# A change to a kernel

A Trainium2 kernel in raw Bass. Each change is traced through the code before it is run; then its result is given, and at the end why.

## The inputs

The reference program's inputs, by name, type and shape:

~~~text
x: float32 [2048, 64]
adj: int32 [2048, 2048]
L0_gnn_W: float32 [64, 64]
L0_gnn_a: float32 [128, 1]
L1_gnn_W: float32 [64, 64]
L1_gnn_a: float32 [128, 1]
L2_gnn_W: float32 [2, 64, 64]
L2_gnn_lin_w: float32 [2, 128, 32]
L2_gnn_lin_b: float32 [2, 32]
L2_gnn_attn: float32 [2, 32, 1]
L2_gnn_mlp_w: float32 [192, 64]
L2_gnn_mlp_b: float32 [64]
L3_gnn_w_k: float32 [64, 8]
L3_gnn_w_q: float32 [64, 8]
~~~

## The kernel

This version passes the check below. Parts that the changes do not touch are left out, as marked.

~~~python
import math
from contextlib import ExitStack
import concourse.bass as bass
from concourse import mybir
P = 128
N = 2048
F = 64
NB = N // P
CH = 1024
NCH = N // CH
CB = CH // P
HB = CB // 2
BANK = 512
U = 4
GAT = 4
# ... lines 16 to 24 left out
FIX = GAT
# ... lines 26 to 31 left out
CONST = {}
_at = 0
for _name, _width in (("ident", P), ("center", P), ("half", 2), ("lwT", 2 * P), ("atv", 2), ("lbv", 2),
                      ("av", GAT * 2), ("pick", 2), ("wt", GAT * 2 * (F + 2)), ("win", WIN), ("wTt", GAT * P)):
# ... lines 36 to 39 left out
LATE = {"mw": (0, 3 * P), "wkq": (3 * P, 4 * EMB), "mb": (3 * P + 4 * EMB, 1),
        "restore": (3 * P + 4 * EMB + 1, P)}
LATE_WIDTH = 4 * P + 4 * EMB + 1
def program(nc, xT_d, cst_d, late_d, adjT_d, out_d):
# ... lines 44 to 47 left out
    with ctx:
# ... lines 49 to 52 left out
        def sem(name):
            return ctx.enter_context(nc.semaphore(name))
# ... lines 55 to 67 left out
        def const(name):
            if name in LATE:
                at, width = LATE[name]
                return late[:, at:at + width]
            at, width = CONST[name]
            return cst[:, at:at + width]
        ident, center, pick = const("ident"), const("center"), const("pick")
        wt = const("wt").rearrange("p (l k) -> p l k", l=GAT)
        wt4 = const("wt").rearrange("p (l h f) -> p l h f", l=GAT, h=2)
        half = const("half")
# ... lines 78 to 80 left out
        wTt = const("wTt")[0:F].rearrange("p (l k) -> p l k", l=GAT)
        av = const("av")[0:F].rearrange("p (l t) -> p l t", l=GAT)
# ... lines 83 to 95 left out
        hq = sb("hq", [P, NCH, BANK])
# ... lines 97 to 107 left out
        sq = sb("sq", [P, NCH, BANK])
# ... lines 109 to 125 left out
        nvs = sb("nvs", [P, GAT])
        nvb = sb("nvb", [P, GAT])
# ... lines 128 to 131 left out
        ff = sb("ff", [P, NB])
# ... lines 133 to 143 left out
        sT = sq[:, 1, :]
        seed = sb("seed", [P, 2])
        cg = h0
        Y = [t[:] for t in Wh]
        recB = [hq[:, c, :] for c in range(NCH)]
        z = [sS[:], sq[:, 0, :]]
        X = [ps(f"X{k}", [P, CH]) for k in range(2)]
        PROD = [ps(f"PROD{k}", [P, BANK]) for k in range(2)]
        S = ps("S", [P, BANK])
        M = ps("M", [P, BANK])
        EA = [M, S]
        EB = PROD
# ... lines 156 to 172 left out
        d_psum = sem("d_psum")
        sq_ready = sem("sq_ready")
        g_ready = sem("g_ready")
        h_ready = sem("h_ready")
        var_psum = sem("var_psum")
# ... lines 178 to 214 left out
        rec_ready = sem("rec_ready")
        rec_psum = sem("rec_psum")
        om_ready = sem("om_ready")
        t_ready = sem("t_ready")
        rp_ready = sem("rp_ready")
        e_ready = sem("e_ready")
        mlp_psum = sem("mlp_psum")
        c2_psum = sem("c2_psum")
        cg_ready = sem("cg_ready")
        sq2_ready = sem("sq2_ready")
# ... lines 225 to 230 stand in the diff
        top_scores = sem("top_scores")
        top_read = sem("top_read")
        part_scores = sem("part_scores")
        part_read = sem("part_read")
        m3_ready = sem("m3_ready")
        mrow_psum = sem("mrow_psum")
        mrow_ready = sem("mrow_ready")
        s_ready = sem("s_ready")
        a_masked = sem("a_masked")
        a_ready = sem("a_ready")
# ... lines 241 to 252 left out
        PART = [M, S, PROD[1]]
# ... lines 254 to 260 left out
        def back(n):
            return PROD[0][:] if n == 0 else (X[0][:, BANK:CH], M[:])[n % 2]
# ... lines 263 to 277 left out
        def blocks(c, hh):
            return slice(CB * c + HB * hh, CB * c + HB * (hh + 1))
        def bank(c, hh):
            return (EA, EB)[hh][c]
        def shift_bank(l, q):
            if l == 0 and q >= 2:
                return (PROD[1], M)[q - 2][:]
            return X[q // 2][:, (q % 2) * BANK:(q % 2 + 1) * BANK]
        def row_bank(n, hh):
            if n < NCH:
                return bank(n % 2, hh)
            return (X[1][:, 0:BANK] if n % 2 == 0 else M, EB[n % 2])[hh]
        def slot(n):
            return stage[:, SLOT_OF[n], :] if SLOT_OF[n] < 8 else aB[:, CH:N].bitcast(i32)
        def uses(n):
            return sum(1 for m in range(n + 1) if SLOT_OF[m] == SLOT_OF[n])
        def by_dve(n):
            return n < NB and n % 3 == 0
        def copies_by_dve(n):
            return sum(1 for m in range(n + 1) if by_dve(m))
        def copies_by_act(n):
# ... lines 299 to 304 stand in the diff
            return slice(F * hh, F * (hh + 1))
        def cols(c):
            return slice(c * CH, (c + 1) * CH)
        def half_cols(c, hh):
            return slice(c * CH + hh * BANK, c * CH + (hh + 1) * BANK)
        @block.sync
        def _(sp):
            sp.dma_start(cst[:, 0:FIRST], cst_d[:, 0:FIRST]).then_inc(ld_c, 16)
            sp.dma_start(x[:], xT_d.rearrange("c p n -> p c n")).then_inc(ld_x, 16)
            for n in range(NCH * NB):
# ... lines 315 to 329 left out
        def _(pool):
# ... lines 331 to 341 left out
            def inverse_root(dst, src):
                n_root[0] += 1
                pool.wait_ge(var_ready, n_root[0])
                pool.tensor_tensor(dst, src, mhalf[:], ALU.pow).then_inc(r_ready, 1)
            def below_one(c):
                pool.tensor_scalar(xq[:, c, :], x[:, c, :], -1.0, None, ALU.add).then_inc(xq_ready, 1)
            def mix_terms(c):
                pool.wait_ge(h0_ready, c + 1)
                pool.tensor_scalar(xq[:, c, :], h0[:, c, :], SLOPE, -(1 - SLOPE), ALU.mult, ALU.add).then_inc(xq_ready, 1)
# ... lines 351 to 357 left out
                below_one(c)
            for lf in (1, 2):
                for c in range(NCH):
                    inverse_root(part_of(rr, c), part_of(var, c))
                    if lf == 1:
                        pool.wait_ge(x_new, c + 1)
                        below_one(c)
            for c in range(NCH):
                mix_terms(c)
            pool.wait_ge(reachsq_ready, 1)
# ... lines 368 to 380 stand in the diff
                act.activation(row3[:], EB[n % 2][:].bitcast(bf16)[0:PARTS, :], ACT.Copy).then_inc(wrow_ready, 1)
            def w_broadcast(n):
                c = n % 2
                act.wait_ge(wB_psum, n + 1)
                for hh in range(2):
                    act.activation(wB[:, half_cols(c, hh)], row_bank(n, hh)[:], ACT.Copy).then_inc(wB_ready, 1)
            def shift_rows(l, lo, hi):
                act.wait_ge(nv_param, 1 + l // 3)
                for q in range(lo, hi):
                    act.wait_ge(nv_psum, 4 * l + q + 1)
                    act.activation(aB[:, q * BANK:(q + 1) * BANK], shift_bank(l, q),
                                   ACT.Identity, bias=nvb[:, l:l + 1], scale=nvs[:, l:l + 1]).then_inc(nv_ready, 1)
# ... lines 393 to 402 left out
            def sum_copy(l, c):
                act.wait_ge(p_free, (NCH * l + c + 1) * NB // 2)
                act.activation(sS[:], S[:], ACT.Copy).then_inc(s_copied, 1)
                act.wait_ge(prod_done, NCH * l + c + 1)
                act.activation(pS, PROD[c][:], ACT.Copy).then_inc(p_copied, 1)
            def elu_exp(l, c):
# ... lines 409 to 414 left out
                elif n == 7:
                    act.wait_ge(mlp_psum, 1)
                if l < 2:
                    ins = act.activation(eo, om, ACT.Exp)
                else:
                    ins = act.activation(eo, om, ACT.Exp, bias=lnS[:, 0:1])
                ins.then_inc(e_ready, 1)
            def feature_squares():
                act.wait_ge(h0_ready, NCH)
                act.activation(g[:].rearrange("p c n -> p (c n)"), Wh[0][:].rearrange("p b f -> p (b f)"),
# ... lines 425 to 437 stand in the diff
                b, part = n % NB, cols(n // NB)
                act.wait_ge(adj_ready, n + 1)
                act.activation(adj[:, b, part], nadj[:, b, part], ACT.Identity, bias=1.0,
                               saturate=False).then_inc(adj8_act, 1)
            adjacency8(1)
            adjacency8(2)
            w_row(0)
            w_broadcast(0)
            adjacency8(4)
            adjacency8(5)
# ... lines 448 to 452 left out
            for l in range(GAT):
# ... lines 454 to 473 left out
                for k in range(NB):
# ... lines 475 to 481 left out
                    if k == 11 and l == 3:
                        square(2 * GAT - 2)
# ... lines 484 to 493 left out
            def max_rows(c):
                act.wait_ge(mrow_psum, c + 1)
                act.activation(KQ[KPAD:KROWS, c, 0, :], PROD[1][:].bitcast(bf16)[KPAD:KROWS, :], ACT.Copy).then_inc(mrow_ready, 1)
# ... lines 497 to 499 left out
            def totals_copy(c):
                act.wait_ge(q_psum, c + 1)
                if c:
                    act.wait_ge(rowsum_psum, c)
                act.activation(sT, PROD[c][:], ACT.Copy).then_inc(rowsum_ready, 1)
            def reciprocal_copy(c):
                act.wait_ge(rowrec_psum, c + 1)
                act.activation(recB[c], (M, X[0])[c][:, 0:BANK], ACT.Copy).then_inc(recB_ready, 1)
            def turned(n):
                act.wait_ge(zT_psum, n + 1)
                q, c = n // NCH, n % NCH
                new = Y[q % 2][:, CB * c:CB * (c + 1), :].rearrange("p (h b) f -> p b h f", h=2)
                act.activation(new, back(n).rearrange("p (b h f) -> p b h f", b=HB, h=2),
                               ACT.Copy).then_inc(y_ready, 1)
# ... lines 514 to 520 stand in the diff
                if k == LOW_AT + 2:
                    max_rows(1)
            for k in range(NB):
                attention(NB + k)
                if k == 2:
                    totals_copy(0)
                if k == 8:
                    reciprocal_copy(0)
                if k == 14:
                    turned(0)
            totals_copy(1)
# ... lines 532 to 535 left out
        def _(pe):
            pe.wait_ge(consts, N_C)
            pe.wait_ge(ld_c, 16)
            for l in range(2):
# ... lines 540 to 542 left out
                last = pe.matmul(X[0][:, 8 + l:9 + l], lbv[:, l:l + 1].broadcast_to([32, P]), atv[:, l:l + 1],
                                 start=True, stop=True)
            last.then_inc(pe_prep, 1)
            def repeat(bank_of, count):
                for _ in range(count):
                    pe.matmul(bank_of[:, 0:BANK], bigI[:], nadj[:, 0, 0:BANK], start=True, stop=True)
            def centre(n):
                out = EB[n % 2][:]
                if n < 2:
                    pe.matmul(out, center, x[:, n, :], start=True, stop=True).then_inc(d_psum, 1)
                elif n % 2 == 0:
                    pe.wait_ge(p_copied, n - 1)
                    pe.wait_ge(x_new, n - 1)
                    pe.matmul(out, center, x[:, 0, :], start=True, stop=True).then_inc(d_psum, 1)
                else:
                    pe.wait_ge(rp_ready, n - 1)
                    pe.matmul(out, center, rp, start=False, stop=False)
                    pe.wait_ge(e_ready, n - 1)
                    pe.matmul(out, center, eo, start=False, stop=True).then_inc(d_psum, 1)
            def centre_old(n):
                pe.wait_ge(p_copied, n - 1)
                pe.wait_ge(xq_ready, n - 1)
                pe.matmul(EB[n % 2][:], center, xq[:, n % 2, :], start=True, stop=False)
            def column_sums(out, c, at):
                for bb in range(HB):
                    last = pe.matmul(out[:, at + 2 * bb:at + 2 * bb + 2], sq[:, c, bb * P:(bb + 1) * P], half,
                                     start=True, stop=True)
                return last
            def variances(n):
                pe.wait_ge(sq_ready, n + 1)
                column_sums(sums_of(n), n % 2, 300).then_inc(var_psum, 1)
            def features(n):
                lf, c = n // 2, n % 2
                src = g if lf < 3 else h1
                if lf < 3:
                    pe.wait_ge(g_ready, n + 1)
                    pe.wait_ge(var_ready, n + 1)
                else:
                    pe.wait_ge(h_ready, c + 1)
                width = 2 * (F + 2)
                for bb in range(HB):
                    last = pe.matmul(bank(c, bb // 2)[:, (bb % 2) * width:(bb % 2 + 1) * width],
                                     src[:, c, bb * P:(bb + 1) * P], wt[:, lf, :], start=True, stop=True)
                last.then_inc(wh_psum, 1)
            def w_rows(n):
                c = n % 2
                pe.wait_ge(w3_ready, n + 1)
                for b in range(CB):
                    last = pe.transpose(EB[c][:].bitcast(bf16)[0:PARTS, b * P:(b + 1) * P], w3[:, CB * c + b, :], identb[:])
# ... lines 592 to 598 left out
            def root_broadcast(c):
                pe.wait_ge(wB_ready, 2 * (4 + c + 1))
                for b in range(CB):
                    hh, bb = b // HB, b % HB
                    col = rr[:, CB * c + b:CB * c + b + 1].broadcast_to([P, F])
                    last = pe.matmul(EB[c][feat(hh), bb * P:(bb + 1) * P], col, ident, start=True, stop=True)
                last.then_inc(rb_psum, 1)
            def reach_row():
                pe.wait_ge(vext_ready, 1)
                pe.wait_ge(p_copied, 5)
                pe.transpose(PROD[0][0:2, 0:P], vext[:], ident).then_inc(vrow_psum, 1)
            def reach_spread():
                pe.wait_ge(diag_ready, 1)
                pe.matmul(PROD[0][:, 0:2], onef2[:], diag2[:], start=True, stop=True).then_inc(range_psum, 1)
            def early_levels(l, lo, hi):
                pe.wait_ge(level_ready, 2 * l)
                pe.wait_ge(wh_ready, 2 * (2 * l + 1))
                for jb in range(lo, hi):
                    for q in range(4):
                        pe.matmul(M[WIN * q:WIN * (q + 1), :], level[:, jb, :],
                                  adj[:, jb, q * BANK:(q + 1) * BANK], start=jb == 0, stop=False)
            def top_levels(l):
                pe.wait_ge(level_ready, 2 * l + 1)
                pe.wait_ge(wB_ready, 2 * (2 * l + 1))
                for jb in range(CB if l else 0, NB):
                    if l == 0:
                        chunk_levels(0, jb)
                        continue
                    for q in range(4):
                        last = pe.matmul(M[WIN * q:WIN * (q + 1), :], level[:, jb, :],
                                         adj[:, jb, q * BANK:(q + 1) * BANK], start=jb == 0, stop=jb == NB - 1)
# ... lines 630 to 633 left out
                elif l:
                    repeat(X[0], 4)
                else:
                    for hh in range(2):
                        repeat(X[1][:, hh * BANK:(hh + 1) * BANK], 1)
                shift_products(l, 0, 4 if l else 2)
            def chunk_levels(c, jb):
                if by_dve(NB * c + jb):
                    pe.wait_ge(adj8_dve, copies_by_dve(NB * c + jb))
                else:
                    pe.wait_ge(adj8_act, copies_by_act(NB * c + jb))
                for q in range(2 * c, 2 * c + 2):
                    last = pe.matmul(M[WIN * q:WIN * (q + 1), :], level[:, jb, :],
                                     adj[:, jb, q * BANK:(q + 1) * BANK], start=jb == 0, stop=jb == NB - 1)
                if jb == NB - 1:
                    last.then_inc(top_psum, 1)
            def shift_products(l, lo, hi):
# ... lines 651 to 653 left out
                for q in range(lo, hi):
                    rows = slice(WIN * q, WIN * (q + 1))
# ... lines 656 to 664 left out
            def products(l, c, k):
                t = NB * (NCH * l + c) + k
                pe.wait_ge(p_ready, t + 1)
                for hh in range(2):
                    last = pe.matmul(PROD[c][feat(hh), :], Wh[l % 2][:, k, :], prob[:, t % U, hh * BANK:(hh + 1) * BANK],
# ... lines 670 to 674 left out
            def sums(l, c, k):
# ... lines 676 to 683 left out
                for strip in range(4):
                    tile, hh = t - 1 + strip // 2, strip % 2
                    src = acc[c] if tile == t - 1 and k - 1 in added(c_all) else prob[:, tile % U, :]
                    last = pe.matmul(S[32 * strip:32 * strip + 32, :], onesf[:, 0:32],
                                     src[:, hh * BANK:(hh + 1) * BANK], start=k == first_sum(c_all),
                                     stop=k == NB - 1)
                last.then_inc(p_free, 1)
            def total(l, c):
                pe.wait_ge(s_copied, NCH * l + c + 1)
                for bb in range(HB):
                    last = pe.matmul(EA[c][:, 2 * bb:2 * bb + 2], sS[:, bb * P:(bb + 1) * P], pick, start=True, stop=True)
                last.then_inc(sum_psum, 1)
            def reciprocal_rows(l, c):
                pe.wait_ge(rec_ready, NCH * l + c + 1)
                for bb in range(HB):
                    for hh in range(2):
                        col = rec8[:, 2 * bb + hh:2 * bb + hh + 1].broadcast_to([P, F])
                        last = pe.matmul(EA[c][feat(hh), bb * P:(bb + 1) * P], col, ident, start=True, stop=True)
                last.then_inc(rec_psum, 1)
            def mlp(c):
                n = NCH * 3 + c
                pe.wait_ge(ld_late, 16)
                pe.wait_ge(p_copied, n + 1)
                for k, src in enumerate((h0, h1)):
                    pe.matmul(EB[c][:], mw[:, k, :], src[:, c, :], start=k == 0, stop=False)
                pe.wait_ge(t_ready, n + 1)
                pe.matmul(EB[c][:], mw[:, 2, :], tb, start=False, stop=False)
                pe.wait_ge(e_ready, n + 1)
                pe.matmul(EB[c][:], mw[:, 2, :], eo, start=False, stop=True).then_inc(mlp_psum, 1)
            def centre_mlp(c):
                pe.wait_ge(x_new, 2 * 2 + c + 1)
# ... lines 715 to 721 stand in the diff
                pe.wait_ge(sq2_ready, c + 1)
                column_sums(EB[c], c, 0)
                for bb in range(HB):
                    last = pe.matmul(EB[c][:, 16 + bb * 4 * EMB:16 + (bb + 1) * 4 * EMB],
                                     cg[:, c, bb * P:(bb + 1) * P], wkq, start=True, stop=True)
                last.then_inc(kq_psum, 1)
            def first_turn(c):
                for bb in range(HB):
                    last = pe.transpose(M[:, bb * P:(bb + 1) * P], cg[:, c, bb * P:(bb + 1) * P], ident)
                last.then_inc(y0_psum, 1)
            def key_rows(c):
                pe.wait_ge(kst_ready, c + 1)
                for t, st in ((1, Qst), (0, Kst)):
                    for b in range(CB):
                        last = pe.transpose(bank(c, t)[:].bitcast(bf16)[0:KROWS, b * P:(b + 1) * P], st[:, b, :], identb[:])
# ... lines 737 to 743 left out
            for l in range(GAT):
# ... lines 745 to 750 left out
            pe.matmul(X[1][:, 0:FIX], onesf[0:F, 0:1].broadcast_to([F, P]), wsq[:], start=True,
# ... lines 752 to 757 left out
            for l in range(GAT):
# ... lines 759 to 761 left out
                repeat(M, 17 if l else 8)
# ... lines 763 to 768 left out
                for c in range(NCH):
                    for p in range(NB // 2):
# ... lines 771 to 780 left out
                        if l == 0 and c == 0:
# ... lines 782 to 789 left out
                            for jb in range(4 + k if p else 2, 6 + k if p < 6 else 0):
                                chunk_levels(1, jb)
# ... lines 792 to 826 left out
                        else:
# ... lines 828 to 831 left out
                            if p == 5:
                                variances(6)
                                centre_again(0)
                            if p == 6:
                                keys(0)
                if l == 3:
                    repeat(X[0], 2)
# ... lines 839 to 841 left out
                if l < 2:
# ... lines 843 to 850 left out
                    repeat(X[0], 2)
                if l == 2:
# ... lines 853 to 856 left out
                    repeat(X[0], 4)
            def key_block(c, t, b, side=slice(0, P)):
                return slice(0, KPAD), c, t, slice(b * P + side.start, b * P + side.stop)
            def top_score(s):
                cs, b = s // CB, s % CB
                if s >= 2:
                    pe.wait_ge(top_read, s - 1)
                for hh in range(2):
                    last = pe.matmul(X[s % 2][:, hh * BANK:(hh + 1) * BANK], KQ[key_block(0, 0, b)],
                                     KQ[0:KPAD, cs, 1, hh * BANK:(hh + 1) * BANK], start=True, stop=True)
                last.then_inc(top_scores, 1)
            def part_score(h):
                b, q = h // 4, h % 4
                if h >= 3:
                    pe.wait_ge(part_read, h - 2)
                for side in range(2):
                    last = pe.matmul(PART[h % 3][feat(side), :], KQ[key_block(1, 0, b, feat(side))],
                                     KQ[0:KPAD, q // 2, 1, (q % 2) * BANK:(q % 2 + 1) * BANK], start=True, stop=True)
                last.then_inc(part_scores, 1)
            def max_rows(c):
                pe.wait_ge(m3_ready, c + 1)
# ... lines 878 to 896 stand in the diff
                                         KQ[0:KROWS, jb // CB, 1, (jb % CB) * P + F * side:(jb % CB) * P + F * (side + 1)],
                                         KQ[0:KROWS, c, 0, hh * BANK:(hh + 1) * BANK], start=not by_product(s), stop=True,
                                         skip_group_check=True)
                last.then_inc(s_ready, 1)
            def propagate(out, c, src, jb):
                for hh in range(2):
                    last = pe.matmul(out[feat(hh), :], src[:, jb, :], kept(c, jb)[:, hh * BANK:(hh + 1) * BANK],
                                     start=jb == 0, stop=jb == NB - 1)
                return last
            def absorb(s):
# ... lines 907 to 909 left out
                last = propagate(PROD[s // NB], s // NB, Y[1], s % NB)
                if s % NB == NB - 1:
                    last.then_inc(q_psum, 1)
            def row_totals(c):
                pe.wait_ge(rowsum_ready, c + 1)
                for bb in range(HB):
                    last = pe.matmul((M, X[0])[c][:, 2 * bb:2 * bb + 2], sT[:, bb * P:(bb + 1) * P],
                                     ident[:, F - 1::F], start=True, stop=True)
                last.then_inc(rowsum_psum, 1)
            def spread_totals(c):
                pe.wait_ge(rowrec_ready, c + 1)
                for b in range(CB):
                    hh, bb = b % 2, b // 2
                    col = rec8[:, b:b + 1].broadcast_to([P, F])
                    last = pe.matmul((M, X[0])[c][feat(hh), bb * P:(bb + 1) * P], col, ident, start=True, stop=True)
                last.then_inc(rowrec_psum, 1)
            def turn(n):
# ... lines 927 to 929 left out
                for bb in range(HB):
                    rows = z[n % 2][:, bb * P:(bb + 1) * P]
                    if n < NCH:
                        last = pe.matmul(back(n)[:, bb * P:(bb + 1) * P], rows, restore, start=True, stop=True)
                    else:
                        last = pe.transpose(back(n)[:, bb * P:(bb + 1) * P], rows, ident)
                last.then_inc(zT_psum, 1)
                if n < NCH:
                    if n:
                        pe.wait_ge(x_restored, n)
                    pe.matmul(S[:], restore, z[n], start=True, stop=True).then_inc(restored_psum, 1)
            key_rows(0)
            mlp(1)
            pe.wait_ge(kT_ready, 2)
# ... lines 944 to 969 stand in the diff
                if s + 2 < 2 * NB:
                    score(s + 2)
                for h in range(EARLY + A_ROUND * s, min(EARLY + A_ROUND * (s + 1), 4 * CB)):
                    part_score(h)
                if s == LOW_AT + 1:
                    max_rows(1)
                if s:
                    absorb(s - 1)
                if s == NB + 4:
                    row_totals(0)
# ... lines 980 to 984 left out
            for q in range(1, 4):
                for c in range(NCH):
                    n = NCH * q + c
                    for jb in range(NB):
                        if c == 0 and jb == 0:
# ... lines 990 to 992 left out
                        if c == 0 and jb == CB:
                            pe.wait_ge(y_ready, n)
                        if c == 1 and jb == 0:
                            pe.wait_ge(z_ready, n - 2)
                        last = propagate(PROD[c] if q % 2 == 0 else X[1][:, c * BANK:(c + 1) * BANK], c, Y[(q + 1) % 2], jb)
                        if q == 1 and c == 0:
                            if jb == 1:
                                row_totals(1)
                            if jb == 3:
                                spread_totals(1)
                        if jb == (6 if q == 1 else 3) and n - 1 < 3 * NCH and (c == 0):
                            turn(n - 1)
                        if jb == 4 and c == 1 and q < 3:
# ... lines 1006 to 1008 left out
        def _(dve):
            steps = [0]
            def link(ins):
                steps[0] += 1
                ins.then_inc(dve_step, 1)
                dve.wait_ge(dve_step, steps[0])
            def signal(ins, s, value):
                ins.then_inc(s, 1)
                dve.wait_ge(s, value)
            def bcast(t, n):
                return t.unsqueeze(2).broadcast_to([P, t.shape[1], n])
            def split(src, dst):
                link(dve.tensor_copy(dst[0], src))
                link(dve.tensor_tensor(r1[:], src, dst[0], ALU.subtract))
                link(dve.tensor_copy(dst[1], r1[:]))
# ... lines 1024 to 1030 stand in the diff
                dve.wait_ge(var_psum, n + 1)
                dve.tensor_scalar(var[:, CB * c:CB * (c + 1)].rearrange("p (h b) -> p h b", h=2),
                                  sums_of(n)[:, 300:300 + CB].rearrange("p (b h) -> p h b", h=2), 1.0 / F, 1e-5,
                                  ALU.mult, ALU.add).then_inc(var_ready, 1)
            def quarter(t, c, i):
                return t[:, CB * c:CB * (c + 1)].rearrange("p (h i b) -> p h i b", h=2, i=2)[:, :, i, :]
            def feature_block(n, i):
                return bank(n % 2, i)[:, 0:4 * (F + 2)].rearrange("p (b h f) -> p h b f", b=2, h=2)
            def features(n):
                lf, c = n // 2, n % 2
# ... lines 1041 to 1044 left out
                for i in range(2):
                    raw = feature_block(n, i)[:, :, :, F:F + 2]
                    if lf < 3:
                        scale = quarter(rr, c, i).unsqueeze(3).broadcast_to([P, 2, 2, 2])
                        link(dve.tensor_tensor(dst[:, :, i, :, :], raw, scale, ALU.mult))
                    else:
                        link(dve.tensor_copy(dst[:, :, i, :, :], raw))
            def feature_rows(n, i):
# ... lines 1053 to 1055 left out
                if lf < 3:
                    scale = quarter(rr, c, i).unsqueeze(3).broadcast_to([P, 2, 2, F])
                    ins = dve.tensor_tensor(dst, raw, scale, ALU.mult)
                else:
                    ins = dve.tensor_copy(dst, raw)
                ins.then_inc(wh_ready, 1)
            def row_parts(n):
                lf, c = n // 2, n % 2
                u = uv[lf % 2][:, CB * c:CB * (c + 1), 0]
                if lf < 2:
                    link(dve.tensor_scalar(wS[:], u, -(1 - SLOPE), None, ALU.mult))
                else:
                    link(dve.tensor_scalar(wS[:], u, cb[:, lf - 2:lf - 1], -(1 - SLOPE), ALU.add, ALU.mult))
                signal(split(wS[:], [w3[:, CB * c:CB * (c + 1), k] for k in range(PARTS)]), w3_ready, n + 1)
            def value_levels(l):
# ... lines 1071 to 1073 left out
                dve.tensor_scalar(v8[par][:], v, 1 - SLOPE, None, ALU.mult)
                dve.tensor_scalar(v2[par][:], v, SLOPE, None, ALU.mult)
            def block_levels(l, lo, hi):
                v = uv[l % 2][:, lo:hi, 1]
                link(dve.scalar_tensor_tensor(gridz[:, lo:hi, :], v.unsqueeze(2).broadcast_to([P, hi - lo, WIN]),
                                              istep[:, l:l + 1], win.unsqueeze(1).broadcast_to([P, hi - lo, WIN]),
                                              ALU.mult, ALU.add))
# ... lines 1081 to 1087 left out
            def reach_diagonal():
                dve.wait_ge(vrow_psum, 1)
                link(dve.tensor_reduce(rowx[:], PROD[0][0:2, 0:P], AX.X, ALU.max))
                dve.tensor_scalar(diag2[:], ident[0:2, 0:2], rowx[:], None, ALU.mult).then_inc(diag_ready, 1)
            def reach_square():
                dve.wait_ge(range_psum, 1)
                dve.tensor_scalar(rng[:, 0:1], PROD[0][:, 0:1], 1e-30, None, ALU.max).then_inc(reachsq_ready, 1)
            def reach_bound():
                dve.wait_ge(reach_ready, 1)
                link(dve.tensor_tensor(reach[:], reach[:], rng[:, 0:1], ALU.mult))
                link(dve.tensor_scalar(reach[:], reach[:], (1 - SLOPE) * 1.001 / REACH, SLOPE, ALU.mult, ALU.add))
                link(dve.tensor_scalar(bound[:, 3:4], bound[:, 3:4], reach[:], None, ALU.mult))
                link(dve.tensor_scalar(step[:, 3:4], bound[:, 3:4], 2.0 / SPAN, None, ALU.mult))
                link(dve.reciprocal(istep[:, 3:4], step[:, 3:4]))
                dve.tensor_scalar(nvs[:, 3:4], step[:, 3:4], -1.0, None, ALU.mult)
                signal(dve.scalar_tensor_tensor(nvb[:, 3:4], step[:, 3:4], float(LOW * WIN + LEAN), bound[:, 3:4],
                                                ALU.mult, ALU.add), nv_param, 2)
            def weight_squares():
                dve.wait_ge(prep_ready, 3)
                dst = wt4[0:F, 0:FIX, 0, F + 1:F + 2].rearrange("p l t -> p (l t)")
                dve.tensor_tensor(wsq[:], dst, dst, ALU.mult).then_inc(wsq_ready, 1)
# ... lines 1109 to 1111 left out
            def value_bounds():
                dve.wait_ge(norm_ready, 1)
                link(dve.tensor_tensor(bound[:], norm[:], normsq[:], ALU.mult))
                link(dve.tensor_scalar(bound[:], bound[:], REACH, None, ALU.mult))
                link(dve.tensor_scalar(step[:], bound[:], 2.0 / SPAN, None, ALU.mult))
                link(dve.reciprocal(istep[:], step[:]))
                dve.tensor_scalar(nvs[:, 0:FIX], step[:], -1.0, None, ALU.mult)
                signal(dve.scalar_tensor_tensor(nvb[:, 0:FIX], step[:], float(LOW * WIN + LEAN), bound[:], ALU.mult,
                                                ALU.add), nv_param, 1)
            def top_codes(n, rows):
                dve.wait_ge(top_psum, n)
                dve.tensor_scalar(code[rows, :], M[rows, :].bitcast(i32), float(LOW * 2 ** 16), float(TOP * 2 ** 16), ALU.max,
                                  ALU.min).then_inc(code_ready, 1)
            def low_rows(l, c, hh):
                return sq[:, hh, :] if l == 0 and c == 0 else tbuf[:, hh * BANK:(hh + 1) * BANK]
            def target_first(l, c, hh):
# ... lines 1128 to 1130 left out
                link(dve.scalar_tensor_tensor(low_rows(l, c, hh), aB[:, b], SLOPE, wB[:, b], ALU.mult, ALU.subtract))
# ... lines 1132 to 1142 left out
            def accumulate(l, c, k):
# ... lines 1144 to 1146 left out
                if k == 1:
                    ins = dve.tensor_tensor(acc[c], prob[:, (t - 1) % U, :], prob[:, t % U, :], ALU.add)
                else:
                    dve.wait_ge(p_added, added_by(c_all, k) - 1)
                    ins = dve.tensor_tensor(acc[c], acc[c], prob[:, t % U, :], ALU.add)
                ins.then_inc(p_added, 1)
            def reciprocals(l, c):
                n = NCH * l + c
                dve.wait_ge(sum_psum, n + 1)
                dve.reciprocal(rec8[:], EA[c][:, 0:CB]).then_inc(rec_ready, 1)
            def falling(l, c):
# ... lines 1158 to 1160 left out
                dve.scalar_tensor_tensor(om, pS, 0.0, EA[c][:], ALU.min, ALU.mult).then_inc(om_ready, 1)
            def rising(l, c):
                dve.wait_ge(rec_psum, NCH * l + c + 1)
                dve.wait_ge(p_copied, NCH * l + c + 1)
                signal(dve.scalar_tensor_tensor(rp, pS, 0.0, EA[c][:], ALU.max, ALU.mult), rp_ready, NCH * l + c + 1)
            def shifted(l, c):
# ... lines 1167 to 1169 left out
                signal(dve.scalar_tensor_tensor(tb, rp, s, xq[:, c, :], ALU.mult, ALU.add), t_ready, n + 1)
            def activated(l, c):
                n = NCH * l + c
                dve.wait_ge(e_ready, n + 1)
                ins = dve.tensor_tensor((x, x, h1)[l][:, c, :], tb, eo, ALU.add)
                if l < 2:
                    signal(ins, x_new, n + 1)
                else:
                    signal(ins, h_ready, n - 3)
            def input_rows(c):
                dve.wait_ge(rb_psum, c + 1)
                signal(dve.tensor_tensor(h0[:, c, :], g[:, c, :], EB[c][:], ALU.mult), h0_ready, c + 1)
            def mlp_rows(c):
                dve.wait_ge(ld_late, 16)
                dve.wait_ge(mlp_psum, c + 1)
                ins = dve.scalar_tensor_tensor(x[:, c, :], EB[c][:], mb, x[:, c, :], ALU.add, ALU.add)
                signal(ins, x_new, 2 * 2 + c + 1)
            def norms(c):
                dve.wait_ge(kq_psum, c + 1)
                dve.wait_ge(r_ready, 7 + 2 * c)
                b = slice(CB * c, CB * (c + 1))
                link(dve.tensor_tensor(var[:, b].rearrange("p (h b) -> p h b", h=2),
                                       EB[c][:, 0:CB].rearrange("p (b h) -> p h b", h=2),
                                       rr[:, b].rearrange("p (h b) -> p h b", h=2), ALU.mult))
                link(dve.tensor_tensor(var[:, b], var[:, b], rr[:, b], ALU.mult))
                dve.tensor_scalar(var[:, b], var[:, b], 1e-24, None, ALU.max).then_inc(var_ready, 1)
            def keys_scaled(c):
                dve.wait_ge(r_ready, 8 + 2 * c)
                b = slice(CB * c, CB * (c + 1))
                link(dve.tensor_tensor(ff[:, b], ff[:, b], rr[:, b], ALU.mult))
                link(dve.tensor_scalar(ffk[:, b], ff[:, b], 1.0 / math.sqrt(EMB), None, ALU.mult))
                raw = EB[c][:, 16:16 + HB * 4 * EMB].rearrange("p (b h e) -> p h b e", b=HB, h=2)
                new = kq[:].rearrange("p (h b) t e -> p h b t e", h=2)
                def spread(t):
                    return t[:, b].rearrange("p (h b) -> p h b", h=2).unsqueeze(3).broadcast_to([P, 2, HB, EMB])
                dve.tensor_tensor(new[:, :, :, 0, :], raw[:, :, :, 0:EMB], spread(ffk), ALU.mult)
                link(dve.tensor_tensor(new[:, :, :, 1, :], raw[:, :, :, EMB:], spread(ff), ALU.mult))
            def keys_split(c):
                dve.wait_ge(keys_clear, 3)
                link(dve.tensor_copy(parts[:, :, :, 0, :], kq[:]))
                link(dve.tensor_tensor(kqr[:], kq[:], parts[:, :, :, 0, :], ALU.subtract))
                link(dve.tensor_copy(parts[:, :, :, 1, :], kqr[:]))
                link(dve.tensor_tensor(kqr[:], kqr[:], parts[:, :, :, 1, :], ALU.subtract))
                link(dve.tensor_copy(parts[:, :, :, 2, :], kqr[:]))
                if c:
                    dve.wait_ge(kT_psum, c)
                Ks = Kst[:, :, 0:KR].rearrange("p n (a r) -> p n a r", a=PARTS)
                Qs = Qst[:, :, 0:KR].rearrange("p n (a b e) -> p n a b e", a=PARTS, b=PARTS)
                for t in range(PARTS):
# ... lines 1219 to 1232 stand in the diff
            dve.tensor_scalar(bigI[:], ident, BIG, None, ALU.mult).then_inc(dve_const, 1)
            dve.wait_ge(pe_prep, 1)
            dve.tensor_copy(cb[:], X[0][:, 8:10])
            dve.tensor_copy(av[:, 2:4, :], X[0][0:F, 0:4].rearrange("p (l t) -> p l t", l=2)).then_inc(prep_ready, 1)
            def mask_words(n):
                dve.wait_ge(ld_adj[SLOT_OF[n]], 16 * uses(n))
                dve.tensor_scalar(nadj[:, n % NB, cols(n // NB)], slot(n), 0, -1.0, ALU.is_gt, ALU.add).then_inc(adj_ready, 1)
            def convert(n):
                dve.wait_ge(ld_adj[SLOT_OF[n]], 16 * uses(n))
                if n < NB - 1:
# ... lines 1243 to 1254 left out
            for hh in range(2):
                dve.tensor_copy(wt4[feat(hh), :, hh, F:F + 2],
                                X[0][feat(hh), 16:16 + 2 * GAT].rearrange("p (l t) -> p l t", l=GAT)).then_inc(prep_ready, 1)
# ... lines 1258 to 1270 left out
            for l in range(GAT):
# ... lines 1272 to 1283 left out
                top_codes(l + 2 if l else 1, slice(0, P if l else P // 2))
# ... lines 1285 to 1296 left out
                for k in range(NB):
                    exponents(l, 0, k)
                    if l == 0:
# ... lines 1300 to 1302 left out
                        if k == 13:
                            top_codes(2, slice(P // 2, P))
# ... lines 1305 to 1376 left out
            def top_maxima(s):
                cs, b = s // CB, s % CB
                dve.wait_ge(top_scores, s + 1)
                dve.tensor_reduce(tops[:, b, cs:cs + 1], X[s % 2][:], AX.X, ALU.max).then_inc(top_read, 1)
# ... lines 1381 to 1392 left out
            def masked(s):
                dve.wait_ge(a_ready, s + 1)
                dve.scalar_tensor_tensor(kept(0, s), nadj[:, s, cols(0)], 1.0, kept(0, s), ALU.add,
                                         ALU.mult).then_inc(a_masked, 1)
            def row_reciprocals(c):
# ... lines 1398 to 1400 left out
                dve.reciprocal(rec8[:], (M, X[0])[c][:, 0:CB]).then_inc(rowrec_ready, 1)
            def scaled(n):
# ... lines 1403 to 1409 left out
                src = PROD[c][:] if q % 2 == 0 else X[1][:, c * BANK:(c + 1) * BANK]
                ins = dve.tensor_tensor(z[n % 2], src, recB[c], ALU.mult)
                signal(ins, z_ready, n + 1)
                if q % 2:
                    coef = (0.5, 1.0 / 6.0)[q // 2]
                    ins = dve.scalar_tensor_tensor(x[:, c, :], z[n % 2], coef, x[:, c, :], ALU.mult, ALU.add)
                    if q == 3:
                        ins.then_inc(out_ready, 1)
                    else:
                        link(ins)
            def restored(c):
                dve.wait_ge(restored_psum, c + 1)
                signal(dve.tensor_tensor(x[:, c, :], x[:, c, :], S[:], ALU.add), x_restored, c + 1)
# ... lines 1423 to 1439 stand in the diff
            for h in range(4 * CB):
                part_maxima(h)
            max_parts(1)
            for s in range(NB):
                if not by_product(s):
                    masked(s)
            row_reciprocals(0)
            scaled(0)
            restored(0)
            row_reciprocals(1)
# ... lines 1450 to 1453 left out
def kernel(**inputs):
# ... lines 1455 to 1461 left out
    def put(name, value, rows=slice(None)):
        to, table = (late, LATE) if name in LATE else (cst, CONST)
        at, width = table[name]
        to[rows, at:at + width] = value
    put("ident", np.eye(P))
    put("center", np.kron(np.eye(2), np.eye(F) - 1.0 / F))
# ... lines 1468 to 1471 left out
    for hh in range(2):
        rows = slice(F * hh, F * (hh + 1))
        wide = np.zeros((F, GAT, 2, F + 2), dtype=np.float32)
# ... lines 1475 to 1482 left out
        put("half", np.arange(2) == hh, rows)
        put("mb", a["L2_gnn_mlp_b"].reshape(F, 1), rows)
    restore = np.eye(P)
    for hh in range(2):
# ... lines 1487 to 1491 left out
    put("wTt", np.concatenate([wT, wT], axis=2).reshape(F, -1), slice(0, F))
    av = np.zeros((F, GAT, 2), dtype=np.float32)
    for l, name in enumerate(("L0_gnn_a", "L1_gnn_a")):
        av[:, l, :] = a[name].reshape(2, F).T
    put("av", av.reshape(F, -1), slice(0, F))
    put("lwT", a["L2_gnn_lin_w"].transpose(2, 0, 1).reshape(32, -1), slice(0, 32))
    put("atv", a["L2_gnn_attn"][:, :, 0].T, slice(0, 32))
    put("lbv", a["L2_gnn_lin_b"].T, slice(0, 32))
# ... lines 1500 to 1514 left out
~~~

## The check

Each version is built for the chip and then run in the instruction-level simulator with its race detector on. The run must end, and the outputs must be finite and agree with the reference within bounds. A version can fail by a data race, a semaphore race, a deadlock, NaN or inf, wrong values, a read of memory that it has not written, or a refusal by the build. The simulator fills memory that was never written with NaN and refuses most reads of bytes that still belong to an earlier tile.

## Change 1, to the kernel above

~~~diff
--- before.py
+++ after.py
@@ -225,6 +225,7 @@
         kq_psum = sem("kq_psum")
         y0_psum = sem("y0_psum")
         y0_ready = sem("y0_ready")
+        y0_ones = sem("y0_ones")
         kst_ready = sem("kst_ready")
         kT_psum = sem("kT_psum")
         kT_ready = sem("kT_ready")
@@ -299,6 +300,8 @@
             return sum(1 for m in range(n + 1) if not by_dve(m))
         def centred(n):
             return EA[n % 2] if n >= 6 else EB[n % 2]
+        def again(c):
+            return (M, PROD[0])[c]
         def sums_of(n):
             return EB[n % 2] if n >= 6 else EA[n % 2]
         def feat(hh):
@@ -368,13 +371,19 @@
             pool.tensor_tensor(reach[:], rng[:, 0:1], mhalf[:, 0:1], ALU.pow).then_inc(reach_ready, 1)
             for c in range(NCH):
                 inverse_root(part_of(rr, c), part_of(var, c))
+                if c:
+                    pool.wait_ge(y0_psum, 1)
+                    pool.memset(Y[1][:, :, F - 1:F], 1.0).then_inc(y0_ones, 1)
                 inverse_root(part_of(ff, c), part_of(var, c))
         @block.scalar
         def _(act):
             act.wait_ge(consts, N_C)
             act.activation(seed[:, 0:1], lnS[:], ACT.Square)
             def square(n):
-                act.wait_ge(d_psum, n + 1)
+                if n == 2 * GAT - 1:
+                    act.wait_ge(g_ready, n + 1)
+                else:
+                    act.wait_ge(d_psum, n + 1)
                 act.activation(sq[:, n % 2, :], centred(n)[:], ACT.Square).then_inc(sq_ready, 1)
             def w_row(n):
                 act.wait_ge(wrow_psum, n + 1)
@@ -425,13 +434,22 @@
                                ACT.Square).then_inc(wsquare_ready, 1)
             def centred_copy(c):
                 act.wait_ge(c2_psum, c + 1)
-                act.activation(cg[:, c, :], EA[c][:], ACT.Copy).then_inc(cg_ready, 1)
-                act.activation(sq[:, c, :], EA[c][:], ACT.Square).then_inc(sq2_ready, 1)
+                act.activation(cg[:, c, :], again(c)[:], ACT.Copy).then_inc(cg_ready, 1)
+                act.activation(sq[:, c, :], again(c)[:], ACT.Square).then_inc(sq2_ready, 1)
             def kq_rows(c):
                 act.wait_ge(kT_psum, c + 1)
                 for t in (1, 0):
                     act.activation(KQ[0:KROWS, c, t, :], bank(c, t)[:].bitcast(bf16)[0:KROWS, :],
                                    ACT.Copy).then_inc(kT_ready, 1)
+            def first_rows(c):
+                act.wait_ge(kst_ready, c + 1)
+                act.wait_ge(y0_psum, c + 1)
+                for bb in range(HB):
+                    for hh in range(2):
+                        b = CB * c + HB * hh + bb
+                        ins = act.activation(Y[1][:, b, 0:F - 1], M[:, (2 * bb + hh) * F:(2 * bb + hh) * F + F - 1],
+                                             ACT.Identity, scale=ff[:, b:b + 1])
+                ins.then_inc(y0_ready, 1)
             for n in range(NCH):
                 square(n)
             def adjacency8(n):
@@ -514,7 +532,9 @@
             kq_rows(0)
             square(2 * GAT - 1)
             centred_copy(1)
+            first_rows(0)
             kq_rows(1)
+            first_rows(1)
             max_rows(0)
             for k in range(NB):
                 attention(k)
@@ -715,7 +735,7 @@
                 pe.matmul(EA[c][:], center, x[:, c, :], start=True, stop=True).then_inc(d_psum, 1)
             def centre_again(c):
                 pe.wait_ge(g_ready, 6 + c + 1)
-                pe.matmul(EA[c][:], center, g[:, c, :], start=True, stop=True).then_inc(c2_psum, 1)
+                pe.matmul(again(c)[:], center, g[:, c, :], start=True, stop=True).then_inc(c2_psum, 1)
             def keys(c):
                 pe.wait_ge(var_ready, 7 + 2 * c)
                 pe.wait_ge(cg_ready, c + 1)
@@ -878,19 +898,23 @@
                 for b in range(CB):
                     last = pe.transpose(PROD[1][:].bitcast(bf16)[KPAD:KROWS, b * P:(b + 1) * P], w3[:, CB * c + b, :], identb[:])
                 last.then_inc(mrow_psum, 1)
-            def score(s):
+            def score_masks(s):
                 c, jb = s // NB, s % NB
-                if s % NB == 0:
-                    pe.wait_ge(mrow_ready, c + 1)
-                if s == 0:
+                if s < 2:
                     pe.wait_ge(top_read, NB)
-                if s >= 2:
+                else:
                     pe.wait_ge(a_ready, s - 1)
                 if by_product(s):
                     for hh in range(2):
                         for side in range(2):
                             pe.matmul(X[s % 2][feat(side), hh * BANK:(hh + 1) * BANK], bigI[:, feat(side)],
                                       nadj[:, jb, half_cols(c, hh)], start=True, stop=False, skip_group_check=True)
+            def score(s):
+                c, jb = s // NB, s % NB
+                if s > 1:
+                    score_masks(s)
+                if jb == 0:
+                    pe.wait_ge(mrow_ready, c + 1)
                 for hh in range(2):
                     for side in range(2):
                         last = pe.matmul(X[s % 2][feat(side), hh * BANK:(hh + 1) * BANK],
@@ -944,26 +968,37 @@
             top_score(0)
             centre_mlp(1)
             top_score(1)
+            centre_again(1)
             variances(7)
             top_score(2)
-            centre_again(1)
             first_turn(0)
             top_score(3)
             keys(1)
-            for b in range(4, 7):
-                top_score(b)
+            top_score(4)
+            repeat(PROD[0], 2)
+            top_score(5)
+            repeat(PROD[0], 3)
+            top_score(6)
+            repeat(PROD[0], 4)
+            top_score(7)
+            repeat(PROD[0], 3)
             key_rows(1)
-            top_score(7)
-            pe.wait_ge(y0_ready, 2)
+            pe.wait_ge(y0_ones, 1)
+            pe.wait_ge(y0_ready, 1)
             first_turn(1)
+            repeat(PROD[0], 3)
             pe.wait_ge(kT_ready, 3)
             for b in range(CB, NB):
                 top_score(b)
+                repeat(PROD[0], 2)
             pe.wait_ge(kT_ready, 4)
-            pe.wait_ge(y0_ready, 4)
+            pe.wait_ge(y0_ready, 2)
             part_score(0)
             part_score(1)
+            score_masks(0)
             max_rows(0)
+            score_masks(1)
+            repeat(PROD[0], 2)
             score(0)
             score(1)
             for s in range(2 * NB):
@@ -1024,7 +1059,10 @@
                 link(dve.tensor_tensor(r2[:], r1[:], dst[1], ALU.subtract))
                 return dve.tensor_copy(dst[2], r2[:])
             def clip(n):
-                dve.wait_ge(sq_ready, n + 1)
+                if n == 2 * GAT - 1:
+                    dve.wait_ge(d_psum, n + 1)
+                else:
+                    dve.wait_ge(sq_ready, n + 1)
                 signal(dve.tensor_scalar(g[:, n % 2, :], centred(n)[:], 0.0, None, ALU.max), g_ready, n + 1)
             def variance(n):
                 c = n % 2
@@ -1219,14 +1257,6 @@
                     dve.tensor_copy(Ks[:, :, t, :], parts[:, :, 0, :, :].rearrange("p n a e -> p n (a e)"))
                     ins = dve.tensor_copy(Qs[:, :, :, t, :], parts[:, :, 1, :, :])
                 signal(ins, kst_ready, c + 1)
-            def first_rows(c):
-                dve.wait_ge(y0_psum, c + 1)
-                b = slice(CB * c, CB * (c + 1))
-                new = Y[1][:, b, 0:F - 1].rearrange("p (h b) f -> p b h f", h=2)
-                old = M[:].rearrange("p (b h f) -> p b h f", b=HB, h=2)[:, :, :, 0:F - 1]
-                scale = ff[:, b].rearrange("p (h b) -> p b h", h=2).unsqueeze(3).broadcast_to([P, HB, 2, F - 1])
-                dve.memset(Y[1][:, b, F - 1:F], 1.0).then_inc(y0_ready, 1)
-                dve.tensor_tensor(new, old, scale, ALU.mult).then_inc(y0_ready, 1)
             dve.wait_ge(consts, N_C)
             dve.wait_ge(ld_c, 16)
             dve.tensor_copy(identb[:], ident).then_inc(dve_const, 1)
@@ -1423,17 +1453,17 @@
             mlp_rows(1)
             top_maxima(0)
             clip(7)
+            top_maxima(1)
             variance(7)
-            for b in range(1, 4):
+            for b in range(2, 4):
                 top_maxima(b)
             norms(1)
-            first_rows(0)
-            top_maxima(4)
+            for b in range(4, 6):
+                top_maxima(b)
             keys_scaled(1)
             keys_split(1)
-            for b in range(5, CB):
+            for b in range(6, CB):
                 top_maxima(b)
-            first_rows(1)
             for b in range(CB, NB):
                 top_maxima(b)
             max_parts(0)
~~~

### Trace

1. Hunks in order:
   - Semaphore `y0_ones` is added.
   - `again(c)` returns M for c=0 and PROD[0] for c=1.
   - Pool sets column F-1 of Y[1] after `y0_psum` 1, incrementing `y0_ones`.
   - `square(7)` waits on `g_ready` 8 instead of `d_psum` 8.
   - `centred_copy` reads `again(c)`.
   - ACT gains `first_rows`, reading M and `ff`, writing Y[1], one `y0_ready` each.
   - The ACT call order gains `first_rows(0)` and `first_rows(1)` around `kq_rows(1)`.
   - `centre_again` writes `again(c)`.
   - `score` is split into `score_masks` and the rest.
   - The PE sequence moves `centre_again(1)` ahead of `variances(7)`, adds `repeat(PROD[0], …)` fillers, and moves waits.
   - `clip(7)` waits on `d_psum` 8.
   - DVE `first_rows` is removed and its calls reordered.

2. `square(7)` and `clip(7)`. Both read EA[1], which is S. DVE `clip(7)` waits `d_psum` 8 and increments `g_ready` to 8; ACT `square(7)` waits `g_ready` 8. Could the two wait on each other? `clip(7)` no longer waits on `sq_ready`, so the chain runs d_psum, clip, g_ready, square, sq_ready. It has no cycle, and the two reads of bank S are ordered, which the Trainium skill's PSUM page requires of two engines on one bank and quadrant.

3. `again(1)` is PROD[0]. Is that bank free when `centre_again(1)` writes it? Its last users are `keys(0)`, the DVE reads of its columns, and `key_rows(0)` through `bank(0, 1)`. ACT `kq_rows(0)` then reads it and brings `kT_ready` to 2. PE executes `pe.wait_ge(kT_ready, 2)` before `top_score(0)`, so the bank is free. S, still being read by `square(7)`, is no longer the target, so moving the matmul up makes no clash there.

4. The moved `centre_again(1)`: what did its old place protect? The old PE order was `variances(7)`, `top_score(2)`, `centre_again(1)`. The new order is `top_score(1)`, `centre_again(1)`, `variances(7)`. On ACT the order is `square(2 * GAT - 1)` then `centred_copy(1)`:
   - `square(7)` writes `sq[:, 1, :]` and brings `sq_ready` to 8.
   - `centred_copy(1)` waits only for `c2_psum` 2, copies PROD[0] to `cg[:, 1, :]`, then writes `sq[:, 1, :]` again by `act.activation(sq[:, c, :], again(c)[:], ACT.Square)`.

   On PE, `variances(7)` waits `sq_ready` 8 and reads `sq[:, 1, bb * P:(bb + 1) * P]` for bb = 0..3 into PROD[1] columns 300 to 307.

5. Is the second write of `sq[:, 1, :]` ordered after those four reads? In the old order `c2_psum` 2 came from a matmul behind `variances(7)`. The Trainium skill's TensorE page states that matmuls start and complete in program order, so that increment covered the reads. In the new order `c2_psum` 2 comes from the matmul ahead of `variances(7)` and covers nothing after it. Other candidates:
   - `var_psum` 8 is waited on by DVE `variance(7)`, not by ACT.
   - `var_ready` 9 is waited on by PE `keys(1)` and Pool, not by ACT before the Square.
   - The cg copy preceding the Square on ACT is a delay, not a wait on PE.

   Nothing else stands between: `square(7)` and `centred_copy(1)` are adjacent in the printed ACT list, and `centred_copy` is printed whole. For c=0 the printed order `variances(6)`, `centre_again(0)` keeps the protection, so only c=1 is exposed.

6. Trip with values: g_ready=8 releases both ACT `square(7)` and PE `centre_again(1)`. PE finishes the matmul, c2_psum=2; ACT finishes the square, sq_ready=8. From there PE reads `sq[:, 1, :]` for the variance while ACT does the cg copy and then overwrites the same 512 columns. If ACT is quick, the variance of layer 3 for c=1 sums squares of the twice-centred values. The pair is a write after read that no semaphore orders.

7. `first_rows` on ACT. `ff` is scaled in `keys_scaled(c)` before `kst_ready` c+1, which ACT waits for; M is written by `first_turn(c)`, which increments `y0_psum`. First trip c=0, bb=0, hh=0: b=0, M columns 0..62. Last trip c=1, bb=3, hh=1: b=15, M columns 448..510. The removed DVE form used the same mapping. `first_turn(1)` rewrites M after `y0_ready` 1. This closes.

8. Pool memset covers column 63 of all 16 blocks, disjoint from ACT's columns 0..62. Earlier products reading Wh[1] precede `first_turn(0)` on PE, so `y0_psum` 1 covers them. PE waits `y0_ones` 1 before propagating Y[1]. The new semaphore has one increment and one wait value.

9. Deadlock check. `top_score(s)` needs `top_read` s-1: score 7 needs 6, and DVE performs maxima 0 to 5 before `keys_split(1)`. `key_rows(1)` then needs `kst_ready` 2, whose chain of `kq_psum` 2, `var_ready` 10 and `r_ready` 10 passes Pool's memset after `first_turn(0)`, already issued ahead of `keys(1)`. No cycle appears.

10. Fillers and masks. `repeat(PROD[0], 2)` follows `keys(1)`, which waited `sq2_ready` 2, so both ACT reads of PROD[0] are over. `score_masks(0)` and `(1)` wait `top_read` 16, so X[0] and X[1] have been read; `max_rows(0)` in between uses PROD[1], leaving the open groups intact.

11. The unordered pair of step 5 exists on every schedule, whatever the actual timing, and nothing else found fails. A race detector should report PE reading and ACT writing `sq[:, 1, :]`. The forecast is a data race; the remaining doubt is whether the detector catches it if the cg copy keeps the accesses apart.

Verdict before the run: it fails with a data race (chance of passing: 8 in 100).

### Result

The version failed with a data race.

~~~text
RaceCondition: Single-core race (core 0)
WRITE(sq) without proper synchronization with prior op READ(sq) which is PE instruction #1635, but this WRITE is only synchronized with PE instructions through #1634.
Prior Instruction I-2999 :  PE Matmult wait:S[sq_ready]>=8 out=[dt.float32@PROD1_set+300:[[512, 128], [1, 2]]] in=[dt.float32@cst_set+256:[[1600, 128], [1, 2]], dt.float32@sq_set+512:[[1024, 128], [1, 128]]] start_tensor_calc=True stop_tensor_calc=True tile_size=(128, 128) tile_position=(0, 0) 
Current Instruction I-811 : ACT Activation out=[dt.float32@sq_set+512:[[1024, 128], [1, 512]]] in=[dt.float32@PROD0_set:[[512, 128], [1, 512]], 0, 1, 0] func=ActivationFunctionType.Square  update:S[sq2_ready]++1
~~~

## Trying a fix

Step 5 found this fault. PE #1635 is the first `column_sums` matmul of `variances(7)` (`sq_ready` 8, `PROD1_set+300`); the write is the Square in `centred_copy(1)`, ordered only through #1634. That Square needs `var_psum` 8, which keeps the early `centre_again(1)` in place.

~~~diff
--- before.py
+++ after.py
@@ -436,4 +436,5 @@
                 act.wait_ge(c2_psum, c + 1)
                 act.activation(cg[:, c, :], again(c)[:], ACT.Copy).then_inc(cg_ready, 1)
+                act.wait_ge(var_psum, 6 + c + 1)
                 act.activation(sq[:, c, :], again(c)[:], ACT.Square).then_inc(sq2_ready, 1)
             def kq_rows(c):
~~~

`variances(n)` raises `var_psum` to n + 1, on its last matmul, so counts 7 and 8 cover all reads of each half of `sq`. No cycle arises: `variances(7)` needs only `square(7)`, which stands earlier on ACT, and PE waits for `sq2_ready` 2 only in `keys(1)`. The count-7 wait is already met through `c2_psum` 1. The remaining risk is a second fault hidden in the moved `first_rows`, the fillers or the masks. Chance of passing: 85 in 100.

The patched version passed the check.

The run confirms that one wait in ACT's `centred_copy` is enough for the check; the patched version was not run on a chip. It cures the fault: the second Square now follows the reads of `variances(7)`. The Square can no longer overlap those reads, while `centre_again(1)` stays early. For c=0 the wait repeats an order already given. Calling `centre_again(1)` after `variances(7)` again would be another mend, at the price of that move.

## Why change 1 failed

The deciding rule, from the message, is that a write needs synchronization with an earlier read by another engine. Before the change `variances(7)` was issued ahead of `centre_again(1)`, and by the Trainium skill's TensorE page matmuls complete in program order, so `c2_psum` 2 covered the reads.

On a chip (not run) the hazard is real: the architecture page of the Trainium skill says engines order only through semaphores. An early overwrite would spoil the variance, though the `cg` copy ahead of the Square may often hide it.

The trace in hindsight. The forecast was right. Step 5 decided it: `c2_psum` 2 "covers nothing after it". Step 8's claim that the earlier products on `Wh[1]` come first rests partly on calls in left-out lines. The result settles step 11's doubt: the detector objects although the `cg` copy stands before the Square. The trace named no second fault, and the check found none in the patched version.

To carry over. When an instruction that raises a semaphore is moved ahead of others on its engine, list which of their reads and writes the semaphore used to cover, and check that something else still orders each later conflicting access to those bytes on another engine.
